# Decoder layer: self-attention, cross-attention, then routed and shared experts

A Trainium2 kernel in Tile, and a series of changes to it. Each change is traced through the code, then its result is given.

The kernel runs self-attention and cross-attention block by block, routes every token to six of 32 experts, and adds the shared and routed expert outputs to the rows held in `sum_d`. In `Experts`, each tile holds 128 slots of one expert: Pool gathers token rows by `run_of`, DVE transposes them into `xT`, PE forms gate and up products, ACT and DVE combine them in `gu_s`, DVE transposes again into `guT`, and PE multiplies by `wd`. ACT scales each output row by `self.weight`, and Pool scatters it with an adding DMA at the row given by `self.into`. The loop in `run` is software-pipelined, with `down` two trips behind `gate_up`; weights arrive on the sync queue into four rotating sets. Tracked tile accesses supply the semaphores, and `manual_schedule` keeps PE, DVE, Activation and Pool in written order.

## The inputs

The reference program's inputs, by name, type and shape:

~~~text
x: float32 [32, 128, 512]
ctx_2048: float32 [32, 128, 512]
L0_attn_Wq: float32 [512, 512]
L0_attn_Wk: float32 [512, 512]
L0_attn_Wv: float32 [512, 512]
L0_attn_Wo: float32 [512, 512]
L0_attn_lq1: float32 [16]
L0_attn_lk1: float32 [16]
L0_attn_lq2: float32 [16]
L0_attn_lk2: float32 [16]
L0_xattn_Wq: float32 [128, 128]
L0_xattn_bq: float32 [128]
L0_xattn_Wk: float32 [128, 128]
L0_xattn_bk: float32 [128]
L0_xattn_Wv: float32 [128, 128]
L0_xattn_bv: float32 [128]
L0_xattn_Wo: float32 [128, 128]
L0_xattn_bo: float32 [128]
L0_ffn_gate_w: float32 [512, 32]
L0_ffn_w_gate: float32 [32, 512, 352]
L0_ffn_w_up: float32 [32, 512, 352]
L0_ffn_w_down: float32 [32, 352, 512]
L0_ffn_sw_gate: float32 [512, 704]
L0_ffn_sw_up: float32 [512, 704]
L0_ffn_sw_down: float32 [704, 512]
~~~

## The kernel

This version passes the check below. Parts that the changes do not touch are left out, as marked.

~~~python
import math
from contextlib import ExitStack, nullcontext
import concourse.bass as bass
import concourse.tile as tile
from concourse import mybir
from concourse.bass import ds, ts
from concourse.masks import make_identity
from concourse._compat import with_exitstack
F32 = mybir.dt.float32
I32 = mybir.dt.int32
AF = mybir.ActivationFunctionType
ALU = mybir.AluOpType
AX = mybir.AxisListType
PSUM = bass.MemoryType.PSUM
DRAM = bass.MemoryType.DRAM
P = 128
E = 512
EC = E // P
EPS = 1e-5
LAMBDA_INIT = 0.8 - 0.6 * math.exp(-0.3 * 12)
NEG = -1e30
NX = 32
NG = 4
TOPK = 6
M = 352
SETS = 4
SH = 704
M_CHUNKS = [(0, 128), (128, 128), (256, 96)]
SH_CHUNKS = [(c * P, min(P, SH - c * P)) for c in range((SH + P - 1) // P)]
class Common:
    def __init__(self, tc, const, psum):
        nc = self.nc = tc.nc
        self.tc = tc
        self.psum = psum
        self.ident = const.tile([P, P], F32, name="ident")
        make_identity(nc, self.ident)
        self.mhalf = const.tile([P, 16], F32, name="mhalf")
        nc.vector.memset(self.mhalf, -0.5)
    def banks(self):
        return self.psum.tile([P, 2, E], F32, tag="ps", name="ps")
    def moments(self, pool, src, tag=""):
        nc = self.nc
        stats = pool.tile([P, 6], F32, name=f"{tag}ln_stats")
        nc.vector.bn_stats(out=stats, in_=src)
        mv = pool.tile([P, 2], F32, name=f"{tag}ln_mv")
        nc.vector.bn_aggr(out=mv, in_=stats)
        ve = pool.tile([P, 1], F32, name=f"{tag}ln_ve")
        nc.vector.tensor_scalar(ve, mv[:, 1:2], EPS, None, ALU.add)
        rstd = pool.tile([P, 1], F32, name=f"{tag}ln_rstd")
# ... lines 50 to 52 left out
        down = pool.tile([P, 1], F32, name=f"{tag}ln_down")
        nc.gpsimd.tensor_scalar(down, mv[:, 0:1], rstd, -1.0, ALU.mult, ALU.mult)
        return rstd, down
    def moments_by_sums(self, pool, src, junk, tag):
        nc = self.nc
        sums = pool.tile([P, 2], F32, name=f"{tag}ln_sums")
        nc.scalar.activation(junk, src, AF.Identity, scale=-1.0 / E, accum_out=sums[:, 0:1])
        nc.scalar.activation(junk, src, AF.Square, bias=sums[:, 0:1], accum_out=sums[:, 1:2])
        rstd = pool.tile([P, 1], F32, name=f"{tag}ln_rstd")
        nc.gpsimd.tensor_scalar(rstd, sums[:, 1:2], 1.0 / E, EPS, ALU.mult, ALU.add)
        nc.gpsimd.tensor_tensor(rstd, rstd, self.mhalf[:, 0:1], ALU.pow)
        down = pool.tile([P, 1], F32, name=f"{tag}ln_down")
        nc.gpsimd.tensor_tensor(down, sums[:, 0:1], rstd, ALU.mult)
        return rstd, down
    def normalized(self, out, src, mean, rstd):
        self.nc.vector.tensor_scalar(out, src, mean, rstd, ALU.subtract, ALU.mult)
    def shifted(self, out, src, rstd, down):
        self.nc.scalar.activation(out, src, AF.Identity, bias=down, scale=rstd)
    def turn4(self, src, strided=False):
        tr = self.banks()[:, 0, :].rearrange("p (c x) -> p c x", c=EC)
        pick = "p (x c) -> p c x" if strided else "p (c x) -> p c x"
        cols = src.rearrange(pick, c=EC)
        for c in range(EC):
            self.nc.tensor.transpose(tr[:, c, :], cols[:, c, :], self.ident)
        return tr
class Later:
    def __init__(self):
        self.calls = []
    def put(self, step, phase, call, *args):
        self.calls.append(((step, phase), call, args))
    def run(self, step, phase):
        while self.calls and self.calls[0][0] <= (step, phase):
            _, call, args = self.calls.pop(0)
            call(*args)
def self_attention(cm, x, x1_d, Wq, Wk, Wv, Wo, lq1, lk1, lq2, lk2, heads, heads_in, beside):
    nc, tc, bank = cm.nc, cm.tc, cm.banks
    B = x.shape[0]
    H, D, G = 16, 32, 2
    CP = 2
    ROW = (16, 0)
    with ExitStack() as ctx:
        wp = ctx.enter_context(tc.tile_pool(name="a_w", bufs=1))
        p1 = ctx.enter_context(tc.tile_pool(name="a_p1", bufs=1))
        p2 = ctx.enter_context(tc.tile_pool(name="a_p2", bufs=2))
        pe = ctx.enter_context(tc.tile_pool(name="a_pe", bufs=4))
        early = ExitStack()
        pj = early.enter_context(tc.tile_pool(name="a_pj", bufs=1))
        pj2 = early.enter_context(tc.tile_pool(name="a_pj2", bufs=2))
        xin, xres = {}, {}
        def load(b, queue=nc.sync):
            if b < B:
                xin[b] = pj2.tile([P, E], F32, name="xin")
                queue.dma_start(out=xin[b], in_=x[b])
# ... lines 106 to 113 left out
        w = {
            name: (wp if name == "wo" else pj).tile([P, EC, E], F32, name=name)
# ... lines 116 to 125 left out
        vecs = wp.tile([P, 4, 16], F32, name="lam_vecs")
# ... lines 127 to 130 left out
        begun = wp.tile([P, 1], F32, name="a_begun")
# ... lines 132 to 135 left out
        def measure(b):
            if b < B:
                h[b] = cm.moments(pj2, xin[b], "a_")
        def normalize(b):
            if b < B:
                rstd, down = h[b]
                h[b] = pj2.tile([P, E], F32, name="h")
                cm.shifted(h[b], xin.pop(b), rstd, down)
        def turn_in(b):
            if b >= B:
                return
            g, i = divmod(b, G)
            if i == 0:
                hT[g] = pj2.tile([P, EC, G * P], F32, name="hT")
            tr = cm.turn4(h.pop(b))
            nc.scalar.copy(hT[g][:, :, ts(i, P)], tr)
        def queries_and_keys(g, oc):
            if g * G >= B:
                return
            if oc == 0:
                qT[g] = p2.tile([P, EC, G, P], F32, name="qT")
            kz[g, oc] = p2.tile([P, G, 2, P], F32, name="kz", bufs=7)
            k1[g, oc] = p2.tile([P, G, 2, P], F32, name="k1", bufs=7)
# ... lines 159 to 173 left out
        def values(g, i):
# ... lines 175 to 181 left out
            vs[g, i] = p2.tile([P, E], F32, name="v", bufs=3)
            last_v[0] = nc.scalar.copy(vs[g, i], pv)
        def maxima(b, cp):
# ... lines 185 to 193 left out
            s = sc_of[b, cp] = p2.tile([P, 4, CP, 2, P], F32, name="s")
# ... lines 195 to 219 left out
        def turn_maxima(b, cp):
            g, i = divmod(b, G)
            tr = bank()[:, 0, 0 : 2 * P].rearrange("p (s x) -> p s x", s=2)
            qm[b, cp] = p2.tile([P, 2, CP, P], F32, name="qm")
# ... lines 224 to 231 left out
        def exponentials(b, cp):
# ... lines 233 to 243 left out
            for pair in range(2):
                e = pe.tile([P, 2, CP, 2, P], F32, name="e")
# ... lines 246 to 254 left out
        def weigh(b, cp):
# ... lines 256 to 266 left out
            u[b, cp] = p1.tile([P, 5, 4, D], F32, name="u")
# ... lines 268 to 271 left out
        def divide(b, cp):
            t = u.pop((b, cp))
            rs = p2.tile([P, 2, CP, 4], F32, name="rs")
            nc.vector.reciprocal(rs.rearrange("p s c k -> p k (s c)"), t[:, 4, :, 0 : 2 * CP])
            if cp == 0:
                o[b] = p1.tile([P, 2, 2 * CP, 4 * D], F32, name="o")
# ... lines 278 to 284 left out
        def finish(b):
            both = o.pop(b)
            at = p1.tile([P, H, D], F32, name="at")
# ... lines 288 to 290 left out
            sq = p1.tile([P, H, D], F32, name="sq")
# ... lines 292 to 294 left out
        def norms(b):
            at, sq = an[b]
            ms = p2.tile([P, H], F32, name="ms")
            nc.vector.tensor_reduce(ms, sq, AX.X, ALU.add)
            nc.vector.tensor_scalar(ms, ms, 1.0 / D, EPS, ALU.mult, ALU.add)
            rr = p2.tile([P, H], F32, name="rr")
            nc.gpsimd.tensor_tensor(rr, ms, cm.mhalf, ALU.pow)
            an[b] = at, rr
        def scale_out(b):
            at, rr = an[b]
            an[b] = p1.tile([P, H, D], F32, name="an")
            nc.vector.scalar_tensor_tensor(
                an[b], at, 1.0 - LAMBDA_INIT, rr.unsqueeze(2).broadcast_to([P, H, D]),
                ALU.mult, ALU.mult,
            )
        def turn_out(b):
            t = an.pop(b)
            an[b] = p1.tile([P, EC, P], F32, name="anT")
            nc.vector.transpose(
                an[b].rearrange("p c q -> p (c q)"), t.rearrange("p h d -> p (h d)")
            )
        def load_again(b):
            xres[b] = p2.tile([P, E], F32, name="xres")
            nc.sync.dma_start(out=xres[b], in_=x[b])
# ... lines 319 to 328 left out
        lane = wp.tile([P, 1], I32, name="a_lane")
        nc.gpsimd.iota(lane, pattern=[[0, 1]], base=0, channel_multiplier=1)
        nc.vector.tensor_scalar(lane, lane, 31, None, ALU.bitwise_and)
        extra = wp.tile([P, CP, 2], F32, name="a_extra")
        others = wp.tile([P, 2], F32, name="a_others")
# ... lines 334 to 344 left out
        keep = wp.tile([P, 2], F32, name="a_keep")
        nc.vector.tensor_reduce(keep, heads.rearrange("p (j s) -> p s j", s=2), AX.X, ALU.add)
        causal = wp.tile([P, P], F32, name="causal")
# ... lines 348 to 352 left out
        nm = [wp.tile([P, 2, P], F32, name=f"a_nm{i}") for i in range(2)]
        sm = [wp.tile([P, P], F32, name=f"a_sm{i}") for i in range(2)]
# ... lines 355 to 366 left out
        prod = wp.tile([P, 2, 16], F32, name="lam_prod")
        nc.vector.tensor_tensor(prod, vecs[:, 0:2, :], vecs[:, 2:4, :], ALU.mult)
        dots = wp.tile([P, 2], F32, name="lam_dots")
        nc.vector.tensor_reduce(dots, prod, AX.X, ALU.add)
        exps = wp.tile([P, 2], F32, name="lam_exps")
        nc.scalar.activation(exps, dots, AF.Exp)
        nlam = wp.tile([P, 1], F32, name="nlam")
# ... lines 374 to 406 left out
            def behind():
                return tc.issue_after(last[at[0]].ins) if 0 in at else nullcontext()
# ... lines 409 to 426 left out
class CrossAttention:
    NH, C = 8, 16
    TC = EC
    S = 2 * TC
    Q = P // 32
    ROW = (16, 0)
    LAG = 3
    FIRST, SMALL = -20, 8
    PHASES = range(5)
    def __init__(self, cm, wp, x1_d, x2_d, h3_d, h3T_d, ctx_in, routing):
        self.cm, self.nc, self.wp, self.routing = cm, cm.nc, wp, routing
        self.x1_d, self.x2_d, self.h3_d, self.h3T_d, self.ctx_in = x1_d, x2_d, h3_d, h3T_d, ctx_in
        self.B = ctx_in.shape[0]
        self.src, self.scale, self.rot, self.sided, self.turned = {}, {}, {}, {}, {}
        self.x1, self.expd, self.po, self.out = {}, {}, {}, {}
        self.todo = Later()
    def load_weights(self, Wq, bq, Wk, bk, Wv, bv, Wo, bo, cos, sin, rotT, gate_w):
        def loaded(name, src, shape):
            t = self.wp.tile(shape, F32, name=name)
            self.nc.sync.dma_start(out=t, in_=src)
            return t
# ... lines 448 to 457 left out
    def prepare(self, heads):
        nc, wp = self.nc, self.wp
        TC, NH, C = self.TC, self.NH, self.C
        self.keep = wp.tile([P, 2], F32, name="keep")
        nc.vector.tensor_reduce(self.keep, heads.rearrange("p (j s) -> p s j", s=2), AX.X, ALU.add)
        lane = wp.tile([P, 1], I32, name="lane")
        nc.gpsimd.iota(lane, pattern=[[0, 1]], base=0, channel_multiplier=1)
        nc.vector.tensor_scalar(lane, lane, 31, None, ALU.bitwise_and)
        self.extra = wp.tile([P, 2], F32, name="extra")
# ... lines 467 to 470 left out
        self.zero = wp.tile([P, 1], F32, name="zero")
        nc.vector.memset(self.zero, 0.0)
        self.nm = [[wp.tile([P, TC, P], F32, name=f"nm{s}{i}") for i in range(2)] for s in range(2)]
        self.v2 = [wp.tile([P, TC, NH, 2 * C], F32, name=f"v2{i}") for i in range(2)]
# ... lines 475 to 479 left out
        for n in "qkvo":
            ps = self.cm.banks()[:, 0, 0:P]
            nc.tensor.transpose(ps, self.nat[n], self.cm.ident)
            self.wT[n] = wp.tile([P, P], F32, name=f"{n}T")
            nc.vector.tensor_copy(self.wT[n], ps)
        one = wp.tile([P, 1], F32, name="x_one")
# ... lines 486 to 488 left out
        sign = wp.tile([P, 1], F32, name="sign")
        nc.vector.tensor_copy(sign, ps)
        nc.vector.tensor_scalar(self.sin["k"], self.sin["k"], sign, None, ALU.mult)
        for t, name in ((self.cos, "cosq"), (self.sin, "sinq")):
            t["q"] = wp.tile([P, E], F32, name=name)
# ... lines 494 to 497 left out
    def load(self, b):
        src = self.src
        src[b, "k"] = self.pi.tile([P, E], F32, name="cx")
        self.nc.sync.dma_start(out=src[b, "k"], in_=self.ctx_in[b])
        src[b, "q"] = self.pi.tile([P, E], F32, name="h2")
        self.nc.sync.dma_start(out=src[b, "q"], in_=self.x1_d[b])
    def measure(self, b):
        q = self.sided[b, "q", 0] = self.pi.tile([P, E], F32, name="xq0", bufs=2)
        self.scale[b] = self.cm.moments_by_sums(self.pi, self.src[b, "q"], q, "x_")
    def normalize(self, b):
        self.cm.shifted(self.src[b, "q"], self.src[b, "q"], *self.scale.pop(b))
    def project(self, b, n):
        nc = self.nc
        ps = self.cm.banks()[:, 0, :]
        nc.tensor.matmul(ps, self.wT[n], self.src[b, n], start=True, stop=True)
        t = [self.pi.tile([P, E], F32, name=f"rot{i}") for i in range(3)]
        nc.scalar.activation(t[0], ps, AF.Identity, bias=self.bias[n])
        nc.gpsimd.tensor_tensor(t[1], t[0], self.cos[n], ALU.mult)
        self.rot[b, n] = t
    def rotate(self, b, n):
# ... lines 518 to 522 left out
        for side in range(2):
            bufs = 3 if n == "k" and side else 2
            s = self.sided.get((b, n, side))
            if s is None:
                s = self.pi.tile([P, E], F32, name=f"x{n}{side}", bufs=bufs)
# ... lines 528 to 532 left out
    def values(self, b):
        TC, NH, C = self.TC, self.NH, self.C
# ... lines 535 to 555 left out
    def turn_maxima(self, b, side):
        tr = self.cm.turn4(self.nm[side][b % 2].rearrange("p c x -> p (c x)"))
        self.turned[b, side] = self.p2.tile([P, E], F32, name=f"xqn{side}")
        self.nc.vector.tensor_tensor(
            self.turned[b, side], self.sided.pop((b, "q", side)), tr.rearrange("p c x -> p (c x)"),
            ALU.add,
        )
    def exponentials(self, b, side, c, pair):
# ... lines 564 to 570 left out
        e = self.pp.tile([P, 2, E], F32, name="xp")
        self.nc.scalar.activation(e, sc, AF.Exp)
        self.expd[b, side, c, pair] = e
    def weigh(self, b, side, half):
# ... lines 575 to 584 left out
        if half:
            if side == 0:
                self.out[b] = self.p2.tile([P, 2, E // 32, 32], F32, name="xu", bufs=1)
# ... lines 588 to 590 left out
    def divide(self, b):
        nc, C = self.nc, self.C
        u, n = self.out.pop(b), E // 32
        rs = self.p2.tile([P, 2, n], F32, name="xrs")
        nc.vector.reciprocal(rs, u[:, :, :, C])
        self.out[b] = self.p2.tile([P, n, 2, C], F32, name="xo")
# ... lines 597 to 600 left out
    def turn_out(self, b):
        o = self.out.pop(b)
        self.out[b] = self.p2.tile([P, E], F32, name="xoT")
        self.nc.vector.transpose(self.out[b], o.rearrange("p k s c -> p (k s c)"))
    def load_again(self, b):
        self.x1[b] = self.p2.tile([P, E], F32, name="x1")
        self.nc.sync.dma_start(out=self.x1[b], in_=self.x1_d[b])
# ... lines 608 to 616 left out
    def measure_out(self, b):
        h3 = self.out[b] = self.p2.tile([P, E], F32, name="h3")
        self.scale[b, 2] = self.cm.moments_by_sums(self.p2, self.x1[b], h3, "y_")
    def normalize_out(self, b):
        self.cm.shifted(self.out[b], self.x1.pop(b), *self.scale.pop((b, 2)))
    def hand_over(self, b):
        h3 = self.out.pop(b)
        self.nc.sync.dma_start(out=self.h3_d[ts(b, P), :], in_=h3)
        tr = self.cm.turn4(h3)
        self.out[b] = self.p2.tile([P, EC, P], F32, name="h3T")
        self.nc.scalar.copy(self.out[b], tr)
        self.nc.sync.dma_start(out=self.h3T_d[b], in_=self.out[b])
    def router(self, b):
        h3T = self.out.pop(b)
        pl = self.cm.banks()[:, 0, 0:NX]
        for c in range(EC):
            self.nc.tensor.matmul(
                pl, h3T[:, c, :], self.gw[:, c, :], start=c == 0, stop=c == EC - 1
            )
        self.routing.scores(b, pl)
# ... lines 637 to 678 left out
    def begin(self, pi):
        self.pi = pi
        self.at = self.FIRST
    def advance(self, count, end=None):
        steps, behind = self.steps, self.S + self.LAG
        for _ in range(count):
# ... lines 685 to 697 left out
    def run(self, p2):
        self.p2 = p2
        with ExitStack() as ctx:
            tc = self.cm.tc
            self.pp = ctx.enter_context(tc.tile_pool(name="x_pT", bufs=10, reuse_waits="tile"))
            end = len(self.steps) + self.S + self.LAG + 3
            en = mybir.EngineType
            ctx.enter_context(
                tc.manual_schedule(engines={en.PE, en.DVE, en.Activation, en.Pool})
            )
            self.advance(end - self.at, end)
    def rest(self, count):
        for _ in range(count):
            self.todo.run(self.at, self.PHASES[-1])
            self.at += 1
class Routing:
    def __init__(self, cm, pool, table_ds, NB):
        nc = self.nc = cm.nc
        self.cm, self.pool, self.table_ds = cm, pool, table_ds
        self.REGION = NB
        self.slots = table_ds[0].shape[0]
        self.score, self.left, self.hits, self.entry, self.at = {}, {}, {}, {}, {}
    def prepare(self):
        nc, pool, NB = self.nc, self.pool, self.REGION
        def iota(name, pattern, base, multiplier=0):
            shape = [P] + [n for _, n in pattern]
            t = pool.tile(shape, I32, name=f"{name}_i")
            nc.gpsimd.iota(t, pattern=pattern, base=base, channel_multiplier=multiplier)
            f = pool.tile(shape, F32, name=name)
            nc.vector.tensor_copy(f, t)
            return f
        blank = pool.tile([P, self.slots // P], F32, name="blank")
# ... lines 730 to 738 left out
        self.best = [pool.tile([P, 8], F32, name=f"best{i}") for i in range(2)]
        for t in self.best:
            nc.gpsimd.memset(t, -1.0)
        self.before = pool.tile([P, P], F32, name="before")
# ... lines 743 to 747 left out
        self.ones = pool.tile([P, P], F32, name="ones")
        nc.gpsimd.memset(self.ones, 1.0)
    def small(self, name, shape, dtype=F32, bufs=2):
        return self.pool.tile(shape, dtype, name=name, bufs=bufs)
    def scores(self, b, logits):
        nc = self.nc
        s = self.score[b] = self.small("score", [P, NX])
        nc.scalar.activation(s, logits, AF.Exp, scale=-1.0)
        nc.gpsimd.tensor_scalar(s, s, 1e38, 1.0, ALU.min, ALU.add)
    def sigmoid(self, b):
        nc, s = self.nc, self.score[b]
        nc.vector.reciprocal(s, s)
        best = self.best[b % 2]
        nc.vector.tensor_reduce(
            best[:, 0:NG], s.rearrange("p (g e) -> p g e", g=NG), AX.X, ALU.max
        )
    def groups(self, b):
# ... lines 765 to 767 left out
        which = self.small("g_which", [P, 8], mybir.dt.uint32)
        nc.vector.max_index(which, top, best)
        picked = self.small("g_picked", [P, 8])
        nc.gpsimd.tensor_copy(picked, which)
# ... lines 772 to 778 left out
    def choose(self, b):
        nc = self.nc
        left = self.left.pop(b)
        top = self.small("top", [P, 8])
        nc.vector.max(top, left)
        which = self.small("which", [P, 8], mybir.dt.uint32)
        nc.vector.max_index(which, top, left)
        entry = self.entry[b] = self.small("entry", [P, TOPK, 2])
        total = self.small("total", [P, 1])
        nc.vector.tensor_reduce(total, top[:, 0:TOPK], AX.X, ALU.add)
        nc.vector.reciprocal(total, total)
        picked = self.hits[b] = self.small("picked", [P, 8])
        nc.gpsimd.tensor_copy(picked, which)
        nc.gpsimd.tensor_scalar(entry[:, :, 1], top[:, 0:TOPK], total, 0.0, ALU.mult, ALU.add)
        nc.gpsimd.tensor_copy(
            entry[:, :, 0], self.token[:, b : b + 1].broadcast_to([P, TOPK])
        )
    def take(self, b):
# ... lines 797 to 800 left out
        nc.vector.tensor_tensor(
            hits, self.number.unsqueeze(1).broadcast_to(shape),
            picked[:, 0:TOPK].unsqueeze(2).broadcast_to(shape), ALU.is_equal,
        )
        taken = self.left[b] = self.small("taken", [P, NX])
        nc.vector.tensor_reduce(taken, hits.rearrange("p k e -> p e k"), AX.X, ALU.add)
    def count(self, b):
# ... lines 808 to 815 left out
        nc.gpsimd.tensor_tensor(
            self.hits[b], self.hits[b], place.unsqueeze(1).broadcast_to([P, TOPK, NX]), ALU.mult
        )
    def slots_of(self, b):
        slot = self.small("slot", [P, TOPK])
        self.nc.vector.tensor_reduce(slot, self.hits.pop(b), AX.X, ALU.add)
        at = self.at[b] = self.small("at", [P, TOPK], I32)
        self.nc.gpsimd.tensor_copy(at, slot)
    def enter(self, b, k):
        self.nc.gpsimd.indirect_dma_start(
            out=self.table_ds[k % 2][:, :],
            out_offset=bass.IndirectOffsetOnAxis(ap=self.at[b][:, k : k + 1], axis=0),
            in_=self.entry[b][:, k, :],
            in_offset=None,
            bounds_check=self.slots - 1,
        )
    def tiles(self, eid, fresh, rows, used, usual):
        nc = self.nc
        NT = eid.shape[1]
        part = usual // SETS
        def tile(name, shape, dtype=F32):
            return self.pool.tile(shape, dtype, name=f"t_{name}")
# ... lines 838 to 860 left out
        nc.vector.tensor_scalar(late, no, float(usual), None, ALU.is_ge)
        first = tile("first", [P, NT])
        nc.vector.tensor_scalar(first, no, float(SETS), None, ALU.is_lt)
        nc.vector.tensor_tensor(first, first, late, ALU.max)
        nc.vector.tensor_scalar(ahead, ahead, 0.0, None, ALU.is_equal)
        nc.vector.tensor_tensor(first, first, ahead, ALU.max)
        nc.vector.tensor_tensor(no, no, tile_no, ALU.subtract)
        nc.vector.tensor_tensor(no, no, late, ALU.mult)
# ... lines 869 to 876 left out
        nc.vector.tensor_copy(n, n_i)
        end = tile("end", [P, NX])
        nc.vector.tensor_tensor_scan(end, self.ones[:, 0:NX], n, 0.0, ALU.mult, ALU.add)
        nc.vector.tensor_copy(used, end[:, NX - 1 : NX])
        past = tile("past", [P, NT, NX])
        expert = tile("expert", [P, 2, NT])
        shape = [P, NT, NX]
        for i in range(2):
            if i:
                nc.vector.tensor_scalar(tile_no, tile_no, -1.0, None, ALU.add)
            nc.vector.tensor_tensor(
                past, end.unsqueeze(1).broadcast_to(shape),
                tile_no.unsqueeze(2).broadcast_to(shape), ALU.is_le,
            )
            nc.vector.tensor_reduce(expert[:, i, :], past, AX.X, ALU.add)
            if i == 0:
                nc.vector.tensor_tensor(
                    past, past, n.unsqueeze(1).broadcast_to(shape), ALU.mult
                )
                row = tile("row", [P, NT])
# ... lines 897 to 900 left out
                )
                nc.vector.tensor_scalar(rows, row, float(NX * self.REGION), None, ALU.min)
        nc.vector.tensor_scalar(expert, expert, float(NX - 1), None, ALU.min)
        nc.vector.tensor_copy(eid, expert[:, 0, :])
        other = tile("other", [P, NT])
        nc.vector.tensor_tensor(other, expert[:, 0, :], expert[:, 1, :], ALU.not_equal)
        nc.vector.tensor_tensor(fresh, other, first, ALU.max)
class SharedWeights:
    def __init__(self, cm, pool, sw_gate, sw_up, sw_down):
        self.nc = cm.nc
        n = self.n = len(SH_CHUNKS) - 1
        full, last = n * P, SH - n * P
        self.gate = pool.tile([P, EC, full], F32, name="sg")
        self.up = pool.tile([P, EC, full], F32, name="su")
        self.ends = pool.tile([P, 2, EC, P], F32, name="s_ends")
        self.down = pool.tile([P, n + 1, E], F32, name="sd")
        self.src = sw_gate, sw_up, sw_down
# ... lines 918 to 938 left out
class Shared:
    G = 4
    def __init__(self, cm, h_pool, h3T_d, sum_d, out):
        self.cm, self.h_pool, self.h3T_d, self.sum_d, self.out = cm, h_pool, h3T_d, sum_d, out
        self.NB = h3T_d.shape[0]
        self.hTs, self.x2s = {}, {}
    def use(self, pool, w):
        self.pool, self.w = pool, w
    def load(self, g):
        G = self.G
        if g * G < self.NB and g not in self.hTs:
            self.hTs[g] = self.h_pool.tile([P, G, EC, P], F32, name="s_hT")
            self.cm.nc.sync.dma_start(
                out=self.hTs[g], in_=self.h3T_d[ts(g, G)].rearrange("b p c t -> p b c t")
            )
    def rows_of(self, g, pair):
        b = g * self.G + 2 * pair
        return self.sum_d[ts(b // 2, 2 * P), :].rearrange("(b p) e -> p b e", p=P)
    def load_rows(self, g):
        if g not in self.x2s:
            self.x2s[g] = []
            for pair in range(self.G // 2):
                x2 = self.pool.tile([P, 2, E], F32, name="s_x2", bufs=2)
                self.cm.nc.sync.dma_start(out=x2, in_=self.rows_of(g, pair))
                self.x2s[g].append(x2)
    def group(self, g, final, between=lambda: None):
        nc, cm, pool, w, G = self.cm.nc, self.cm, self.pool, self.w, self.G
        n = len(SH_CHUNKS) - 1
        last = SH - n * P
        self.load(g)
        self.load_rows(g)
        self.load(g + 1)
        hT = self.hTs.pop(g)
        gu = pool.tile([P, n + 1, G, P], F32, name="s_gu")
        for m in range(n):
            pgu = cm.banks().rearrange("p two (i t) -> p two i t", i=G)
            for i, part in enumerate((w.gate, w.up)):
                for c in range(EC):
                    nc.tensor.matmul(
                        pgu[:, i], part[:, c, ts(m, P)], hT[:, :, c, :],
                        start=c == 0, stop=c == EC - 1,
                    )
                if i == 0:
                    between()
            act = pool.tile([P, G, P], F32, name="s_act", bufs=2)
            nc.scalar.activation(act, pgu[:, 0], AF.Silu)
            nc.vector.tensor_tensor(gu[:, m], act, pgu[:, 1], ALU.mult)
            between()
        pgu = cm.banks().rearrange("p two (i t) -> p two i t", i=G)
        for order in range(2):
            for c in range(EC):
                nc.tensor.matmul(
                    pgu[:, order, 0:2], w.ends[:, order, c, :], hT[:, order::2, c, :],
                    start=c == 0, stop=c == EC - 1,
                )
        act = pool.tile([P, G, P], F32, name="s_act", bufs=2)
        for order in range(2):
            gate, up = slice(order * last, (order + 1) * last), slice((1 - order) * last, (2 - order) * last)
            nc.scalar.activation(act[up, 0:2], pgu[gate, order, 0:2], AF.Silu)
            nc.vector.tensor_tensor(gu[up, n, order::2], act[up, 0:2], pgu[up, order, 0:2], ALU.mult)
        between()
        for pair in range(G // 2):
            b = g * G + 2 * pair
            x2 = self.x2s[g][pair]
            py = cm.banks()
            for i in range(2):
                for m in range(n):
                    nc.tensor.matmul(
                        py[:, i, :], gu[:, m, 2 * pair + i, :], w.down[:, m, :],
                        start=m == 0, stop=False,
                    )
                between()
            for i in range(2):
                part = slice((1 - i) * last, (2 - i) * last)
                nc.tensor.matmul(
                    py[:, i, :], gu[part, n, 2 * pair + i, :], w.down[part, n, :],
                    start=False, stop=True,
                )
            nc.vector.tensor_tensor(x2, x2, py, ALU.add)
            to = (
                self.out[b : b + 2].rearrange("b p e -> p b e") if final else self.rows_of(g, pair)
            )
            nc.sync.dma_start(out=to, in_=x2)
class Experts:
    Q = 4
    RUN = 96
    def __init__(
        self, cm, ctx, table_ds, h3_d, sum_d, w_gate, w_up, w_down, eid, fresh, rows, n_tiles
    ):
        self.cm, self.h3_d, self.sum_d, self.eid, self.fresh = cm, h3_d, sum_d, eid, fresh
        self.w_in, self.w_out, self.n_tiles = (w_gate, w_up), w_down, n_tiles
        nc, tc = cm.nc, cm.tc
        def pool(name, bufs):
            return ctx.enter_context(
                tc.tile_pool(name=name, bufs=bufs, side="right", reuse_waits="tile")
            )
        cp, self.p2 = pool("e_c", 1), pool("e_p2", 2)
        T = h3_d.shape[0]
        self.T, self.cp, self.rows, self.table_ds = T, cp, rows, table_ds
        self.NT = rows.shape[1]
        self.wg = [cp.tile([P, EC, M], F32, name=f"wg{s}") for s in range(SETS)]
        self.wu = [cp.tile([P, EC, M], F32, name=f"wu{s}") for s in range(SETS)]
        self.wd = [cp.tile([P, len(M_CHUNKS), E], F32, name=f"wd{s}") for s in range(SETS)]
        self.gu_s = cp.tile([P, M], F32, name="e_gu")
        self.row_i = cp.tile([P, 2], I32, name="e_row_i")
        self.row = cp.tile([P, 2], F32, name="e_row")
        self.last, self.expert = None, {}
        self.got, self.spread = {}, {}
        self.xr, self.xT, self.guT = {}, {}, {}
    def fetch(self):
        nc = self.cm.nc
        for j in range(self.NT):
            self.got[j] = [
                self.p2.tile([P, E], F32, name=("e_y", "e_xT")[j % 2])[:, 0 : 2 * P].rearrange(
                    "p (s o) -> p s o", o=2
                )
                for i in range(len(self.table_ds))
            ]
            for t, table_d in zip(self.got[j], self.table_ds):
                nc.gpsimd.indirect_dma_start(
                    out=t.rearrange("p s o -> p (s o)"),
                    out_offset=None,
                    in_=table_d.rearrange("(n s) o -> n (s o)", s=P),
                    in_offset=bass.IndirectOffsetOnAxis(ap=self.rows[:, j : j + 1], axis=0),
                    bounds_check=table_d.shape[0] // P - 1,
                )
        nc.gpsimd.iota(self.row_i, pattern=[[0, 2]], base=self.T + 1, channel_multiplier=1)
    def arrange(self, j):
        nc = self.cm.nc
        got = self.got[j]
        nc.vector.tensor_tensor(got[0], got[0], got[1], ALU.add)
        runs = self.spread[j] = self.p2.tile([P, self.Q, self.Q, 32], F32, name="e_xr", bufs=3)
        for t in range(self.Q):
            nc.vector.tensor_copy(
                runs[:, t], got[0][:, ts(t, 32), 0].unsqueeze(1).broadcast_to([P, self.Q, 32])
            )
    def turn_tables(self):
        nc, cm = self.cm.nc, self.cm
        self.entry_ps = cm.banks().rearrange("p o (j t) -> p o j t", j=EC)
        self.parts_ps = cm.banks().rearrange("p o (t j x) -> p (o t) j x", t=2, j=2)
        for j in range(self.NT):
            got, runs = self.got.pop(j), self.spread.pop(j)
            for o in range(2):
                nc.tensor.transpose(self.entry_ps[:, o, j, :], got[0][:, :, o], cm.ident)
            for t in range(self.Q):
                nc.tensor.transpose(
                    self.parts_ps[:, t, j, :], runs[:, t].rearrange("p q i -> p (q i)"), cm.ident
                )
    def places(self):
        nc, cp, T, n_tiles = self.cm.nc, self.cp, self.T, self.n_tiles
        entry = self.entry_ps.rearrange("p o j t -> p o (j t)")[:, :, 0:n_tiles]
        self.weight = cp.tile([P, n_tiles], F32, name="e_weight")
# ... lines 1091 to 1095 left out
        self.run_of = cp.tile([P, self.Q, self.NT * P], I32, name="e_run_of")
# ... lines 1097 to 1101 left out
        none = cp.tile([P, n_tiles], F32, name="e_none")
        nc.vector.tensor_scalar(none, entry[:, 0, :], 0.0, row[:, 0:1], ALU.is_equal, ALU.mult)
        self.into = cp.tile([P, n_tiles], I32, name="e_into")
        nc.vector.scalar_tensor_tensor(self.into, entry[:, 0, :], -1.0, none, ALU.add, ALU.add)
    def weights_in(self, i):
        if i >= self.end:
            return
        nc, tc = self.cm.nc, self.cm.tc
        at = slice(i % P, i % P + 1), slice(i // P, i // P + 1)
        with tc.issue_after(self.last.ins) if self.last else nullcontext():
            e = nc.values_load(
                self.eid[at], engines=[mybir.EngineType.SP], min_val=0, max_val=NX - 1
            )
            new = nc.values_load(
                self.fresh[at], engines=[mybir.EngineType.SP], min_val=0, max_val=1
            )
        self.expert[i] = e, new
        for w, src in zip((self.wg, self.wu), self.w_in):
            self.last = nc.sync.dma_start(
                out=w[i % SETS], in_=src[ds(e, 1)].rearrange("o (p c) m -> p (o c) m", p=P), cond=new
            )
    def weights_out(self, i):
        if i >= self.end:
            return
        e, new = self.expert.pop(i)
        wd, src = self.wd[i % SETS], self.w_out[ds(e, 1)]
        top = (self.Q - 1) * 32
        m = (self.Q - 1) * self.RUN
        self.cm.nc.sync.dma_start(
            out=wd[0:top], in_=src[:, 0:m, :].rearrange("o (p c) m -> p (o c) m", p=top), cond=new
        )
        self.last = self.cm.nc.sync.dma_start(
            out=wd[top:P, 0:2, :], in_=src[:, m:M, :].rearrange("o (p c) m -> p (o c) m", c=2),
            cond=new,
        )
    def tokens(self, i):
        if i >= self.end:
            return
        xr = self.xr[i] = self.p2.tile([P, self.Q, P], F32, name="e_xr", bufs=3)
        for t in range(self.Q):
            self.cm.nc.gpsimd.indirect_dma_start(
                out=xr[:, t, :],
                out_offset=None,
                in_=self.h3_d.rearrange("t (q f) -> (t q) f", q=self.Q),
                in_offset=bass.IndirectOffsetOnAxis(ap=self.run_of[:, t, i : i + 1], axis=0),
                bounds_check=self.Q * self.T - 1,
            )
    def turn_in(self, i):
        if i >= self.end:
            return
        xT = self.xT[i] = self.p2.tile([P, EC, P], F32, name="e_xT")
        self.cm.nc.vector.transpose(
            xT.rearrange("p c (t i) -> p c t i", t=self.Q),
            self.xr.pop(i).rearrange("p t (j c) -> p c t j", c=EC),
        )
    def gate_up(self, i):
        if i >= self.end:
            return
        nc = self.cm.nc
        pgu = self.cm.banks()
        t, s = self.xT.pop(i), i % SETS
        for half, w in enumerate((self.wg[s], self.wu[s])):
            for c in range(EC):
                nc.tensor.matmul(
                    pgu[:, half, 0:M], t[:, c, :], w[:, c, :], start=c == 0, stop=c == EC - 1
                )
        act = self.p2.tile([P, M], F32, name="e_act", bufs=1)
        nc.scalar.activation(act, pgu[:, 0, 0:M], AF.Silu)
        nc.vector.tensor_tensor(self.gu_s, act, pgu[:, 1, 0:M], ALU.mult)
    def turn_out(self, i):
        if not self.first <= i < self.end:
            return
        t = self.guT[i] = self.p2.tile([P, len(M_CHUNKS), P], F32, name="e_guT")
        for q in range(self.Q):
            n = min(self.RUN, M - q * self.RUN) // 32
            for s in range(self.Q):
                self.cm.nc.vector.transpose(
                    t[ts(q, 32), 0:n, ts(s, 32)],
                    self.gu_s[ts(s, 32), ds(q * self.RUN, 32 * n)].rearrange(
                        "p (j c) -> p c j", c=n
                    ),
                )
    def down(self, i):
        nc = self.cm.nc
        py = self.cm.banks()[:, 0, :]
        t, s = self.guT.pop(i), i % SETS
        for c, (_, n) in enumerate(M_CHUNKS):
            nc.tensor.matmul(
                py, t[:n, c, :], self.wd[s][:n, c, :], start=c == 0, stop=c == len(M_CHUNKS) - 1
            )
        y = self.p2.tile([P, E], F32, name="e_y")
        nc.scalar.mul(y, py, self.weight[:, i : i + 1])
        nc.gpsimd.indirect_dma_start(
            out=self.sum_d[:, :],
            out_offset=bass.IndirectOffsetOnAxis(ap=self.into[:, i : i + 1], axis=0),
            in_=y[:, :],
            in_offset=None,
            bounds_check=self.T + P - 1,
            compute_op=ALU.add,
        )
    def begin(self, first, end):
        self.first, self.end, self.last = first, end, None
        for i in range(first, first + SETS):
            self.weights_in(i)
            self.weights_out(i)
    def first_tokens(self):
        for i in range(self.first, self.first + 3):
            self.tokens(i)
    def run(self):
        first, en = self.first, mybir.EngineType
        with self.cm.tc.manual_schedule(engines={en.PE, en.DVE, en.Activation, en.Pool}):
            for i in range(first, first + 2):
                self.turn_in(i)
                self.tokens(i + 3)
            for i in range(first, self.end + 2):
                self.gate_up(i)
                self.turn_out(i)
                self.turn_in(i + 2)
                self.weights_in(i + SETS)
                if i > first + 1:
                    self.down(i - 2)
                    self.weights_out(i - 2 + SETS)
                self.tokens(i + 5)
@with_exitstack
def decoder_kernel(
    ctx, tc, x, ctx_in, aWq, aWk, aWv, aWo, lq1, lk1, lq2, lk2,
    xWq, xbq, xWk, xbk, xWv, xbv, xWo, xbo,
    gate_w, w_gate, w_up, w_down, sw_gate, sw_up, sw_down,
    cos, sin, rotT, heads_in, out,
):
    nc = tc.nc
    B = x.shape[0]
    T = B * P
    n_tiles = T * TOPK // P + NX - 1
    usual = T * TOPK // P + NX // 2
    const = ctx.enter_context(tc.tile_pool(name="const", bufs=1))
    dram = ctx.enter_context(tc.tile_pool(name="dram", bufs=1, space=DRAM))
    psum = ctx.enter_context(tc.tile_pool(name="psum", bufs=4, space=PSUM))
    cm = Common(tc, const, psum)
    heads = const.tile([P, 8], F32, name="heads")
    NT = -(-n_tiles // P)
    eid = const.tile([P, NT], I32, name="eid")
    fresh = const.tile([P, NT], I32, name="fresh")
    rows = const.tile([P, NT], I32, name="rows")
    x1_d = dram.tile([B, P, E], F32, name="x1_d")
    h3_d = dram.tile([T, E], F32, name="h3_d")
    h3T_d = dram.tile([B, P, EC, P], F32, name="h3T_d")
    table_ds = [dram.tile([(NX * B + 2) * P, 2], F32, name=f"table_d{i}") for i in range(2)]
    sum_d = dram.tile([T + P, E], F32, name="sum_d")
    x2_d = sum_d[0:T, :].rearrange("(b p) e -> b p e", p=P)
    used = const.tile([P, 1], I32, name="used")
    with tc.tile_pool(name="x_w", bufs=1, side="right") as x_w:
        rest = x_w.tile([P, E], F32, name="rest")
        nc.gpsimd.memset(rest, 0.0)
        routing = Routing(cm, x_w, table_ds, B)
        cross = CrossAttention(cm, x_w, x1_d, x2_d, h3_d, h3T_d, ctx_in, routing)
        cross.plan(lambda: s_w.load(), lambda: shared.load(0))
        x_ctx = ExitStack()
        def begin():
            cross.begin(
                x_ctx.enter_context(
                    tc.tile_pool(name="x_in", bufs=2, side="right", reuse_waits="tile")
                )
            )
            cross.advance(7)
# ... lines 1267 to 1278 left out
        s_w_pool = ctx.enter_context(tc.tile_pool(name="s_w", bufs=1, reuse_waits="tile"))
        s_w = SharedWeights(cm, s_w_pool, sw_gate, sw_up, sw_down)
        s_h_pool = ctx.enter_context(tc.tile_pool(name="s_h", bufs=2, reuse_waits="tile"))
        shared = Shared(cm, s_h_pool, h3T_d, sum_d, out)
        p2 = ctx.enter_context(tc.tile_pool(name="x_p2", bufs=2, reuse_waits="tile"))
        cross.run(p2)
        x_ctx.close()
        s_pool = ctx.enter_context(tc.tile_pool(name="s_p", bufs=1, reuse_waits="tile"))
        shared.use(s_pool, s_w)
        en = mybir.EngineType
        in_order = {en.PE, en.DVE, en.Activation, en.Pool}
        todo = [lambda: cross.rest(2)] * 34 + [
            lambda: routing.tiles(eid, fresh, rows, used, usual),
            lambda: nc.sync.dma_start(out=sum_d[T : T + P, :], in_=rest),
        ]
        def between():
            if todo:
                todo.pop(0)()
        EARLY = 3
        with tc.manual_schedule(engines=in_order):
            for g in range(EARLY - 1):
                shared.group(g, False, between)
            while todo:
                between()
    e_ctx = ctx.enter_context(ExitStack())
    with tc.manual_schedule(engines=in_order):
        experts = Experts(
            cm, e_ctx, table_ds, h3_d, sum_d, w_gate, w_up, w_down, eid, fresh, rows, n_tiles
        )
        shared.load_rows(EARLY - 1)
        experts.begin(0, usual)
        experts.fetch()
        nothing = lambda: None
        todo += [nothing] * 3 + [
            lambda: experts.arrange(0),
            lambda: experts.arrange(1),
            nothing,
            experts.turn_tables,
            experts.places,
            experts.first_tokens,
        ]
        shared.group(EARLY - 1, False, between)
        while todo:
            between()
    experts.run()
    many = nc.values_load(used[0:1, 0:1], min_val=1, max_val=n_tiles)
    with tc.If(many > usual):
        experts.begin(usual, n_tiles)
        experts.first_tokens()
        experts.run()
    done = EARLY * Shared.G
    for i in range(2):
        b = done // 2
        nc.sync.dma_start(
            out=out[ts(i, b)].rearrange("b (p r) e -> (b p) (r e)", r=4),
            in_=sum_d[ts(i, b * P), :].rearrange("(p r) e -> p (r e)", r=4),
        )
    for g in range(EARLY, B // Shared.G):
        shared.group(g, True)
_INS = [
    'x', 'ctx_2048', 'L0_attn_Wq', 'L0_attn_Wk', 'L0_attn_Wv', 'L0_attn_Wo', 'L0_attn_lq1',
# ... lines 1340 to 1344 left out
def _constants():
# ... lines 1346 to 1350 left out
    cos = np.tile(np.cos(pos).T, (n, 1)).astype(np.float32)
    sin = np.tile(np.sin(pos).T, (n, 1)).astype(np.float32)
# ... lines 1353 to 1358 left out
    heads = (np.arange(P)[:, None] // width == np.arange(n)[None, :]).astype(np.float32)
    return {"cos": cos, "sin": sin, "rotT": rotT, "heads": heads}
def kernel(**inputs):
    import numpy as _np
# ... lines 1363 to 1369 left out
    for name, value in named.items():
        a = _np.ascontiguousarray(value)
        arrays[f"in_{name}_dram"] = a
        args.append(nc.dram_tensor(f"in_{name}_dram", a.shape, _mybir.dt.from_np(a.dtype), kind="ExternalInput").ap())
    shape = inputs["x"].shape
    out = nc.dram_tensor("out_0_dram", shape, F32, kind="ExternalOutput").ap()
    with _tile.TileContext(nc) as tc:
        decoder_kernel(tc, *args, out)
    r = _run(nc, [arrays], core_ids=[0])
    return r.results[0]["out_0_dram"]
~~~

## The check

Each version is built for the chip and then run in the instruction-level simulator with its race detector on. The run must end, and the outputs must be finite and agree with the reference within bounds. A version can fail by a data race (a PSUM bank conflict among them), a semaphore race, a deadlock, NaN or inf, wrong values, a read of memory that it has not written, or a refusal by the build. The simulator fills memory that was never written with NaN and refuses most reads of bytes that still belong to an earlier tile. Tile gives a tile its slot at its first write; tiles of one tag take their slots in the order in which the code first writes them, while other ready work may be reordered; a deadlock over slots is found when the kernel is built.

## Change 1, to the kernel above

~~~diff
--- before.py
+++ after.py
@@ -1039,12 +1039,11 @@
         self.wg = [cp.tile([P, EC, M], F32, name=f"wg{s}") for s in range(SETS)]
         self.wu = [cp.tile([P, EC, M], F32, name=f"wu{s}") for s in range(SETS)]
         self.wd = [cp.tile([P, len(M_CHUNKS), E], F32, name=f"wd{s}") for s in range(SETS)]
-        self.gu_s = cp.tile([P, M], F32, name="e_gu")
         self.row_i = cp.tile([P, 2], I32, name="e_row_i")
         self.row = cp.tile([P, 2], F32, name="e_row")
         self.last, self.expert = None, {}
         self.got, self.spread = {}, {}
-        self.xr, self.xT, self.guT = {}, {}, {}
+        self.xr, self.xT, self.gr, self.guT = {}, {}, {}, {}
     def fetch(self):
         nc = self.cm.nc
         for j in range(self.NT):
@@ -1068,9 +1067,11 @@
         got = self.got[j]
         nc.vector.tensor_tensor(got[0], got[0], got[1], ALU.add)
         runs = self.spread[j] = self.p2.tile([P, self.Q, self.Q, 32], F32, name="e_xr", bufs=3)
+        slots = got[0][:, :, 0].rearrange("p (b t a) -> p t a b", b=self.Q, t=self.Q)
         for t in range(self.Q):
             nc.vector.tensor_copy(
-                runs[:, t], got[0][:, ts(t, 32), 0].unsqueeze(1).broadcast_to([P, self.Q, 32])
+                runs[:, t].rearrange("p q (a b) -> p q a b", b=self.Q),
+                slots[:, t].unsqueeze(1).broadcast_to([P, self.Q, 32 // self.Q, self.Q]),
             )
     def turn_tables(self):
         nc, cm = self.cm.nc, self.cm
@@ -1167,20 +1168,27 @@
                 )
         act = self.p2.tile([P, M], F32, name="e_act", bufs=1)
         nc.scalar.activation(act, pgu[:, 0, 0:M], AF.Silu)
-        nc.vector.tensor_tensor(self.gu_s, act, pgu[:, 1, 0:M], ALU.mult)
+        gu = self.gu_s[i % 2]
+        nc.vector.tensor_tensor(gu[:, 0:M], act, pgu[:, 1, 0:M], ALU.mult)
+        gr = self.gr[i] = self.p3.tile([P, self.Q, self.RUN], F32, name="e_gr", bufs=3)
+        for q in range(self.Q):
+            nc.scalar.dma_start(
+                out=gr[ts(q, 32)], in_=gu[:, ts(q, self.RUN)]
+            )
+    def room(self, pool):
+        self.p3 = pool
+        self.gu_s = [pool.tile([P, self.Q * self.RUN], F32, name=f"e_gu{i}") for i in range(2)]
+        for t in self.gu_s:
+            self.cm.nc.gpsimd.memset(t, 0.0)
     def turn_out(self, i):
-        if not self.first <= i < self.end:
-            return
+        g = self.gr.pop(i)
         t = self.guT[i] = self.p2.tile([P, len(M_CHUNKS), P], F32, name="e_guT")
-        for q in range(self.Q):
-            n = min(self.RUN, M - q * self.RUN) // 32
-            for s in range(self.Q):
-                self.cm.nc.vector.transpose(
-                    t[ts(q, 32), 0:n, ts(s, 32)],
-                    self.gu_s[ts(s, 32), ds(q * self.RUN, 32 * n)].rearrange(
-                        "p (j c) -> p c j", c=n
-                    ),
-                )
+        top = (self.Q - 1) * 32
+        for rows, n in ((slice(0, top), 3), (slice(top, P), 2)):
+            self.cm.nc.vector.transpose(
+                t[rows, 0:n, :].rearrange("p c (t i) -> p c t i", t=self.Q),
+                g[rows, :, 0 : 32 * n].rearrange("p t (j c) -> p c t j", c=n),
+            )
     def down(self, i):
         nc = self.cm.nc
         py = self.cm.banks()[:, 0, :]
@@ -1189,7 +1197,7 @@
             nc.tensor.matmul(
                 py, t[:n, c, :], self.wd[s][:n, c, :], start=c == 0, stop=c == len(M_CHUNKS) - 1
             )
-        y = self.p2.tile([P, E], F32, name="e_y")
+        y = self.p3.tile([P, E], F32, name="e_out", bufs=4)
         nc.scalar.mul(y, py, self.weight[:, i : i + 1])
         nc.gpsimd.indirect_dma_start(
             out=self.sum_d[:, :],
@@ -1215,8 +1223,9 @@
                 self.tokens(i + 3)
             for i in range(first, self.end + 2):
                 self.gate_up(i)
-                self.turn_out(i)
                 self.turn_in(i + 2)
+                if first < i <= self.end:
+                    self.turn_out(i - 1)
                 self.weights_in(i + SETS)
                 if i > first + 1:
                     self.down(i - 2)
@@ -1280,10 +1289,11 @@
         s_w = SharedWeights(cm, s_w_pool, sw_gate, sw_up, sw_down)
         s_h_pool = ctx.enter_context(tc.tile_pool(name="s_h", bufs=2, reuse_waits="tile"))
         shared = Shared(cm, s_h_pool, h3T_d, sum_d, out)
-        p2 = ctx.enter_context(tc.tile_pool(name="x_p2", bufs=2, reuse_waits="tile"))
+        x_out = ExitStack()
+        p2 = x_out.enter_context(tc.tile_pool(name="x_p2", bufs=2, reuse_waits="tile"))
         cross.run(p2)
         x_ctx.close()
-        s_pool = ctx.enter_context(tc.tile_pool(name="s_p", bufs=1, reuse_waits="tile"))
+        s_pool = x_out.enter_context(tc.tile_pool(name="s_p", bufs=1, reuse_waits="tile"))
         shared.use(s_pool, s_w)
         en = mybir.EngineType
         in_order = {en.PE, en.DVE, en.Activation, en.Pool}
@@ -1320,12 +1330,17 @@
         shared.group(EARLY - 1, False, between)
         while todo:
             between()
+    x_out.close()
+    e_out = ExitStack()
+    experts.room(e_out.enter_context(tc.tile_pool(name="e_p3", bufs=1, reuse_waits="tile")))
     experts.run()
     many = nc.values_load(used[0:1, 0:1], min_val=1, max_val=n_tiles)
     with tc.If(many > usual):
         experts.begin(usual, n_tiles)
         experts.first_tokens()
         experts.run()
+    e_out.close()
+    shared.use(ctx.enter_context(tc.tile_pool(name="s_p", bufs=1, reuse_waits="tile")), s_w)
     done = EARLY * Shared.G
     for i in range(2):
         b = done // 2
~~~

The per-block transposes in `Experts.turn_out` give way to DMAs from double-buffered `gu_s` into `e_gr` with one step of delay, `arrange` reorders the slots, and a new `e_p3` pool replaces `x_p2` and `s_p`. Two things are to be checked: whether the columns of `guT` match the slot order of `self.weight` and `self.into`, and whether nothing still needs a closed pool's tiles.

`slots` splits a slot number as 32b + 8t + a, and the copy puts it at position 4a + b of `runs[:, t]`. With k = 8t + a, `tokens` and `turn_in` therefore bring slot 32b + k to column 4k + b of `xT`, hence to row 4k + b of `gu`. Each DMA pairs [32, 4, 96] with [128, 96], so `gr[32q+k, b, m]` is `gu[4k+b, 96q+m]`, and `turn_out` writes it to column 32b + k of `guT`. `entry_ps` is a plain transpose, so partition 32b + k of `self.into` is the same slot. The two orders cancel. `room` zeroes all 384 columns of both `gu_s` buffers, so the DMA of block q = 3 reads nothing unwritten.

After `x_out.close()` no printed line calls `cross`; both `while todo:` loops have drained. The `s_gu`, `s_act` and `s_x2` tiles of group 2 have their last use inside `shared.group`. `hTs[3]`, loaded ahead, lies in `s_h`, which stays open, as does `s_w`. `shared.use` installs a new `s_p` before group 3 allocates. `e_p3` takes 4608 + 3072 + 8192 = 15,872 bytes per partition where `s_p` alone held 24,576, and closes after the `tc.If`.

Verdict: it passes the check.

Result: the version passed the check.

## Change 2, on top of change 1

~~~diff
--- before.py
+++ after.py
@@ -1067,11 +1067,9 @@
         got = self.got[j]
         nc.vector.tensor_tensor(got[0], got[0], got[1], ALU.add)
         runs = self.spread[j] = self.p2.tile([P, self.Q, self.Q, 32], F32, name="e_xr", bufs=3)
-        slots = got[0][:, :, 0].rearrange("p (b t a) -> p t a b", b=self.Q, t=self.Q)
         for t in range(self.Q):
             nc.vector.tensor_copy(
-                runs[:, t].rearrange("p q (a b) -> p q a b", b=self.Q),
-                slots[:, t].unsqueeze(1).broadcast_to([P, self.Q, 32 // self.Q, self.Q]),
+                runs[:, t], got[0][:, ts(t, 32), 0].unsqueeze(1).broadcast_to([P, self.Q, 32])
             )
     def turn_tables(self):
         nc, cm = self.cm.nc, self.cm
~~~

The copies in `arrange` that fill `runs` go back to 32 consecutive slots per `t`, while the DMAs into `e_gr` and the later transposes stay. Two things are to be checked: whether the four copies write all of `runs` before `turn_tables` reads it, and whether the token order given by `run_of`, after the regrouping through `gr`, matches `self.weight` and `self.into` in `down`.

Each copy fills `runs[:, t]`, which is 4 × 32 elements, from `got[0][:, ts(t, 32), 0]`, and four values of `t` cover the 512 elements of the tile. `turn_tables` transposes `runs[:, t]` afterwards, with the accesses tracked, so it reads finished data.

Position i of `runs[:, t]` is now slot 32t + i. `tokens` gathers in that order and `turn_in` writes column 32t + i of `xT`, so row r of `gu` is slot r. The DMAs in `gate_up` pair `gr[ts(q, 32)]`, shape [32, 4, 96], with `gu[:, ts(q, self.RUN)]`, shape [128, 96]: row 4i + t goes to partition 32q + i, index t. `turn_out` then writes it to column 32t + i of `guT`.

So row 32t + i of `py` holds slot 4i + t, while partition 32t + i of `self.into`, taken from the plain transpose `entry_ps`, names slot 32t + i. The two agree only for 3i = 31t, which is rows 0 and 127. Row 1 carries slot 4 but is scaled and added for slot 1. The other 126 rows mix tokens in `sum_d`, and `out` inherits that.

Verdict: it gives wrong values.

Result: the version gave wrong values.

~~~text
output 0 (32, 128, 512): relative error 9.178e-01 (under 2e-2 is asked for); farthest at (0, 42, 104): 0.46180644631385803 for -6.4807658195495605
~~~

## Change 3, on top of change 1

This one passes the check and is taken as given; later changes start from it.

~~~diff
--- before.py
+++ after.py
@@ -1033,17 +1033,19 @@
                 tc.tile_pool(name=name, bufs=bufs, side="right", reuse_waits="tile")
             )
         cp, self.p2 = pool("e_c", 1), pool("e_p2", 2)
+        self.dram = ctx.enter_context(tc.tile_pool(name="e_dram", bufs=4, space=DRAM))
         T = h3_d.shape[0]
         self.T, self.cp, self.rows, self.table_ds = T, cp, rows, table_ds
         self.NT = rows.shape[1]
         self.wg = [cp.tile([P, EC, M], F32, name=f"wg{s}") for s in range(SETS)]
         self.wu = [cp.tile([P, EC, M], F32, name=f"wu{s}") for s in range(SETS)]
         self.wd = [cp.tile([P, len(M_CHUNKS), E], F32, name=f"wd{s}") for s in range(SETS)]
+        self.gu_s = cp.tile([P, self.Q * self.RUN], F32, name="e_gu")
         self.row_i = cp.tile([P, 2], I32, name="e_row_i")
         self.row = cp.tile([P, 2], F32, name="e_row")
         self.last, self.expert = None, {}
         self.got, self.spread = {}, {}
-        self.xr, self.xT, self.gr, self.guT = {}, {}, {}, {}
+        self.xr, self.xT, self.gu, self.gr, self.guT = {}, {}, {}, {}, {}
     def fetch(self):
         nc = self.cm.nc
         for j in range(self.NT):
@@ -1061,6 +1063,7 @@
                     in_offset=bass.IndirectOffsetOnAxis(ap=self.rows[:, j : j + 1], axis=0),
                     bounds_check=table_d.shape[0] // P - 1,
                 )
+        nc.gpsimd.memset(self.gu_s, 0.0)
         nc.gpsimd.iota(self.row_i, pattern=[[0, 2]], base=self.T + 1, channel_multiplier=1)
     def arrange(self, j):
         nc = self.cm.nc
@@ -1168,18 +1171,18 @@
                 )
         act = self.p2.tile([P, M], F32, name="e_act", bufs=1)
         nc.scalar.activation(act, pgu[:, 0, 0:M], AF.Silu)
-        gu = self.gu_s[i % 2]
-        nc.vector.tensor_tensor(gu[:, 0:M], act, pgu[:, 1, 0:M], ALU.mult)
-        gr = self.gr[i] = self.p3.tile([P, self.Q, self.RUN], F32, name="e_gr", bufs=3)
-        for q in range(self.Q):
-            nc.scalar.dma_start(
-                out=gr[ts(q, 32)], in_=gu[:, ts(q, self.RUN)]
-            )
-    def room(self, pool):
-        self.p3 = pool
-        self.gu_s = [pool.tile([P, self.Q * self.RUN], F32, name=f"e_gu{i}") for i in range(2)]
-        for t in self.gu_s:
-            self.cm.nc.gpsimd.memset(t, 0.0)
+        nc.vector.tensor_tensor(self.gu_s[:, 0:M], act, pgu[:, 1, 0:M], ALU.mult)
+        self.gu[i] = self.dram.tile([self.Q, P, self.RUN], F32, name="e_gu_d")
+        nc.scalar.dma_start(
+            out=self.gu[i].rearrange("q s m -> s q m"),
+            in_=self.gu_s.rearrange("s (q m) -> s q m", q=self.Q),
+        )
+    def part_out(self, i):
+        gr = self.gr[i] = self.p2.tile([P, self.Q, self.RUN], F32, name="e_gr")
+        self.cm.nc.scalar.dma_start(
+            out=gr.rearrange("p t m -> p (t m)"),
+            in_=self.gu.pop(i).rearrange("q (i t) m -> (q i) (t m)", t=self.Q),
+        )
     def turn_out(self, i):
         g = self.gr.pop(i)
         t = self.guT[i] = self.p2.tile([P, len(M_CHUNKS), P], F32, name="e_guT")
@@ -1197,7 +1200,7 @@
             nc.tensor.matmul(
                 py, t[:n, c, :], self.wd[s][:n, c, :], start=c == 0, stop=c == len(M_CHUNKS) - 1
             )
-        y = self.p3.tile([P, E], F32, name="e_out", bufs=4)
+        y = self.p2.tile([P, E], F32, name="e_y")
         nc.scalar.mul(y, py, self.weight[:, i : i + 1])
         nc.gpsimd.indirect_dma_start(
             out=self.sum_d[:, :],
@@ -1230,6 +1233,8 @@
                 if i > first + 1:
                     self.down(i - 2)
                     self.weights_out(i - 2 + SETS)
+                if i < self.end:
+                    self.part_out(i)
                 self.tokens(i + 5)
 @with_exitstack
 def decoder_kernel(
@@ -1289,11 +1294,10 @@
         s_w = SharedWeights(cm, s_w_pool, sw_gate, sw_up, sw_down)
         s_h_pool = ctx.enter_context(tc.tile_pool(name="s_h", bufs=2, reuse_waits="tile"))
         shared = Shared(cm, s_h_pool, h3T_d, sum_d, out)
-        x_out = ExitStack()
-        p2 = x_out.enter_context(tc.tile_pool(name="x_p2", bufs=2, reuse_waits="tile"))
+        p2 = ctx.enter_context(tc.tile_pool(name="x_p2", bufs=2, reuse_waits="tile"))
         cross.run(p2)
         x_ctx.close()
-        s_pool = x_out.enter_context(tc.tile_pool(name="s_p", bufs=1, reuse_waits="tile"))
+        s_pool = ctx.enter_context(tc.tile_pool(name="s_p", bufs=1, reuse_waits="tile"))
         shared.use(s_pool, s_w)
         en = mybir.EngineType
         in_order = {en.PE, en.DVE, en.Activation, en.Pool}
@@ -1330,17 +1334,12 @@
         shared.group(EARLY - 1, False, between)
         while todo:
             between()
-    x_out.close()
-    e_out = ExitStack()
-    experts.room(e_out.enter_context(tc.tile_pool(name="e_p3", bufs=1, reuse_waits="tile")))
     experts.run()
     many = nc.values_load(used[0:1, 0:1], min_val=1, max_val=n_tiles)
     with tc.If(many > usual):
         experts.begin(usual, n_tiles)
         experts.first_tokens()
         experts.run()
-    e_out.close()
-    shared.use(ctx.enter_context(tc.tile_pool(name="s_p", bufs=1, reuse_waits="tile")), s_w)
     done = EARLY * Shared.G
     for i in range(2):
         b = done // 2
~~~

## Change 4, on top of change 3

~~~diff
--- before.py
+++ after.py
@@ -1063,7 +1063,6 @@
                     in_offset=bass.IndirectOffsetOnAxis(ap=self.rows[:, j : j + 1], axis=0),
                     bounds_check=table_d.shape[0] // P - 1,
                 )
-        nc.gpsimd.memset(self.gu_s, 0.0)
         nc.gpsimd.iota(self.row_i, pattern=[[0, 2]], base=self.T + 1, channel_multiplier=1)
     def arrange(self, j):
         nc = self.cm.nc
~~~

The memset that zeroes `gu_s` in `fetch` is removed, so only the product in `gate_up` writes that buffer. Two things are to be checked: whether every column of `gu_s` that the DMA into `e_gu_d` reads has been written, and whether `turn_out` and `down` use only those parts of `gr` and `guT` that derive from the first `M` columns.

`gu_s` has `self.Q * self.RUN` = 4 × 96 = 384 columns. In the version it starts from, the memset in `fetch` writes all of them; here the product in `gate_up` is the only writer, and it covers `self.gu_s[:, 0:M]`, columns 0 to 351. The DMA into `e_gu_d` takes `self.gu_s.rearrange("s (q m) -> s q m", q=self.Q)`, and its block q = 3 spans columns 288 to 383. Columns 352 to 383, 128 bytes in each partition, are read without a write.

`e_c` is a `side="right"` pool opened after `x_w` and `x_in`, on the same side, have closed. Those bytes were last held by tiles of these pools, so the first `gate_up` reads bytes still belonging to earlier tiles, and the simulator refuses at this DMA.

In `turn_out` the last 32 partitions use `g[rows, :, 0 : 32 * n]` with n = 2, columns 0 to 63, which are `gu_s` columns 288 to 351. `down` takes 96 partitions of chunk 2. The stale values never reach a result, so only the simulator's rule is broken.

Verdict: it reads memory that it has not written, or goes out of bounds.

Result: the version read memory that it had not written, or went out of bounds.

~~~text
RuntimeError: Attempt to read data for sbuf tensor e_gu_19182 (id: 3106) accessed memory that's potentially conflicting with
  - blank_3717 (line 729, id: 566)
  - token_i_3723 (line 724, id: 567)
~~~
